# A change to a kernel

A Trainium2 kernel in raw Bass. Each change is traced through the code before it is run; then its result is given, and at the end why.

## The reference

~~~python
import numpy as np
import jax
import jax.numpy as jnp
def _softmax(x, axis=-1):
    return jax.nn.softmax(x, axis=axis)
def _gelu(x):
    return jax.nn.gelu(x, approximate=True)
def _silu(x):
    return jax.nn.silu(x)
def _sigmoid(x):
    return jax.nn.sigmoid(x)
def _layernorm(x, axis=-1, eps=1e-05):
    m = jnp.mean(x, axis=axis, keepdims=True)
    v = jnp.var(x, axis=axis, keepdims=True)
    return (x - m) / jnp.sqrt(v + eps)
def _scatter_add(tgt, idx, src, axis=0):
    return tgt.at[idx].add(src)
def _segment_sum(src, seg, n):
    return jax.ops.segment_sum(src, seg, n)
kernel_name = 'mk_cond_resid_d1_seqx_r4_6f3255'
def setup_inputs(seed: int=0):
    np.random.seed(seed)
    _w = jnp.asarray
    def _rec_inputs():
        import jax
        import jax.numpy as jnp
        _rk = jax.random.key(seed)
        x = -0.0003929 + 0.9999 * jax.random.normal(jax.random.fold_in(_rk, 1), (128, 64, 256), jnp.float32)
        _lenS = 64 - jax.random.randint(jax.random.fold_in(_rk, 7), (128,), 0, max(1, 64 // 4) + 1, jnp.int32)
        _lenS2 = 64 - jax.random.randint(jax.random.fold_in(_rk, 8), (128,), 0, max(1, 64 // 4) + 1, jnp.int32)
        itok_B_0_63 = jax.random.randint(jax.random.fold_in(_rk, 11), (128,), 0, 64, jnp.int32)
        return (x, itok_B_0_63)
    x, itok_B_0_63 = _rec_inputs()
    def _L0_cond_setup():
        import jax, jax.numpy as jnp
        import numpy as np
        NUM_CATEGORIES = 64
        INPUT_DIM = 256
        HIDDEN_DIM = 256
        B = 64
        S = 64
        key = jax.random.key(seed)
        kx, kc, kw = jax.random.split(key, 3)
        x = jax.random.normal(kx, (B, S, INPUT_DIM), dtype=jnp.float32)
        cat_ids = jax.random.randint(kc, (B,), 0, NUM_CATEGORIES, dtype=jnp.int32)
        W = 0.02 * jax.random.normal(kw, (NUM_CATEGORIES, INPUT_DIM, HIDDEN_DIM), dtype=jnp.float32)
        b = jnp.zeros((NUM_CATEGORIES, HIDDEN_DIM), dtype=jnp.float32)
        return {'x': x, 'cat_ids': cat_ids, 'W': W, 'b': b}
    _L0_cond_all = _L0_cond_setup()
    _L0_cond_in = {k: v for k, v in _L0_cond_all.items() if k in ('W', 'b')}
    del _L0_cond_all
    return {'x': x, 'itok_B_0_63': itok_B_0_63, 'L0_cond_W': _L0_cond_in['W'], 'L0_cond_b': _L0_cond_in['b']}
def reference(x, itok_B_0_63, L0_cond_W, L0_cond_b):
    import jax
    import jax.numpy as jnp
    def _L0_cond_ref(x, cat_ids, W, b):
        import jax, jax.numpy as jnp
        import numpy as np
        NUM_CATEGORIES = 64
        INPUT_DIM = 256
        HIDDEN_DIM = 256
        B = 64
        S = 64
        selected_W = W[cat_ids]
        selected_b = b[cat_ids]
        out = jnp.einsum('bsd,bdh->bsh', x, selected_W) + selected_b[:, None, :]
        return out
    x = x + _L0_cond_ref(x, itok_B_0_63, L0_cond_W, L0_cond_b)
    return x
_drawn_inputs = setup_inputs
def setup_inputs(seed=0):
    import zlib
    import numpy as np
    out = dict(_drawn_inputs(seed))
    spreads = {'L0_cond_b': (0.0, 0.1)}
    factors = {}
    for name, (base, spread) in spreads.items():
        noise = np.random.default_rng([zlib.crc32(name.encode()), seed]).standard_normal(out[name].shape)
        drawn = base * np.exp(spread * noise) if base else spread * noise
        out[name] = jnp.asarray(drawn.astype(out[name].dtype))
    for name, factor in factors.items():
        out[name] = (out[name] * factor).astype(out[name].dtype)
    return out
~~~

## The kernel

This version passes the check below.

~~~python
from contextlib import ExitStack
import concourse.bass as bass
from concourse import mybir
ALU = mybir.AluOpType
AX_X = mybir.AxisListType.X
F32 = mybir.dt.float32
I32 = mybir.dt.int32
P = 128
GROUP = 8
QUAD = 4
PAIR = 2
X_SLOTS = 4
XT_SLOTS = 2
BANKS = 4
WEIGHT_SLOTS = 8
OUT_SLOTS = 4
LOADS_IN_FLIGHT = 8
WARM_UP = (3, 5)
PLAN_STEPS = {"x": 17, "categories": 21, "out": 22, "sorted": 24}
def build_cond_residual(nc, x, cat, weights, bias, out):
    B, S, D = x.shape
    C, _, H = weights.shape
    K = D // P
    HALF = P // PAIR
    SPREAD = P // GROUP
    ROWS = S // SPREAD
    QUADS = B // QUAD
    GROUPS = B // GROUP
    PAIRS = B // PAIR
    assert B == P and S == HALF and D == H == 2 * P and SPREAD * ROWS == S
    assert WEIGHT_SLOTS == GROUP and C % LOADS_IN_FLIGHT == 0
    x_rows = x.rearrange("b (a r) d -> (b a) (r d)", r=ROWS)
    out_rows = out.rearrange("b s h -> (b s) h")
    weight_loads = weights.rearrange("c (k p) h -> c p k h", p=P)
    with ExitStack() as ctx:
        def sb(name, shape, dt=F32):
            return ctx.enter_context(nc.sbuf_tensor(name, shape, dt))
        def sem(name):
            return ctx.enter_context(nc.semaphore(name))
        w_all = sb("w_all", [P, C, K, H])
        w_slot = sb("w_slot", [P, WEIGHT_SLOTS, K, H])
        x_nat = sb("x_nat", [P, X_SLOTS, ROWS, D])
        xT = sb("xT", [P, XT_SLOTS, K, GROUP, S])
        xbT = sb("xbT", [P, XT_SLOTS, K, GROUP, S])
        out_sb = sb("out_sb", [P, OUT_SLOTS, PAIR, H])
        ident = sb("ident", [P, P])
        zeros = sb("zeros", [P, P])
        iota_free = sb("iota_free", [P, P])
        iota_part = sb("iota_part", [P, 1])
        iota_part_i = sb("iota_part_i", [P, 1], I32)
        spread_i = sb("spread_i", [P, 1], I32)
        fourth_i = sb("fourth_i", [P, 1], I32)
        low_i = sb("low_i", [P, 1], I32)
        row_in_spread = sb("row_in_spread", [P, 1])
        fourth = sb("fourth", [P, 1])
        low = sb("low", [P, 1])
        row_in_half = sb("row_in_half", [P, 1])
        x_row0 = sb("x_row0", [P, 1])
        out_row0 = sb("out_row0", [P, 1])
        cat_row_i = sb("cat_row_i", [P, B], I32)
        cat_col_i = sb("cat_col_i", [P, 1], I32)
        cat_col = sb("cat_col", [P, 1])
        key_row = sb("key_row", [P, B])
        key_col = sb("key_col", [P, 1])
        smaller = sb("smaller", [P, B])
        rank = sb("rank", [P, 1])
        at_position = sb("at_position", [P, B])
        in_category = sb("in_category", [P, C])
        place_of_partition = sb("place_of_partition", [P, GROUP, SPREAD])
        place_fraction = sb("place_fraction", [P, GROUP, SPREAD])
        group_starts = sb("group_starts", [P, GROUPS])
        started = sb("started", [P, GROUPS - 1])
        group_of = sb("group_of", [P, 1])
        rank_in_groups = sb("rank_in_groups", [P, 1])
        which_group = sb("which_group", [P, GROUPS])
        place_in_pair = sb("place_in_pair", [P, PAIR])
        which_pair = sb("which_pair", [P, PAIRS])
        x_place = sb("x_place", [P, GROUP, SPREAD])
        out_row_of = sb("out_row_of", [P, PAIR, HALF])
        x_index = sb("x_index", [P, GROUPS], I32)
        out_index = sb("out_index", [P, PAIRS], I32)
        cat_sorted = sb("cat_sorted", [1, B], I32)
        sorted_in_category = sb("sorted_in_category", [C, B])
        bias_nat = sb("bias_nat", [C, H])
        bias_sorted = sb("bias_sorted", [P, K, B])
        xt_ps = [[ctx.enter_context(nc.psum_tensor(f"xt_ps{g}{k}", [P, ROWS, GROUP, SPREAD], F32))
                  for k in range(K)] for g in range(XT_SLOTS)]
        mm_ps = [ctx.enter_context(nc.psum_tensor(f"mm_ps{r}", [P, PAIR, H], F32))
                 for r in range(BANKS)]
        last_pairs_ps = [ps for n in range(GROUP // QUAD) for ps in (
            mm_ps[(QUADS - GROUP // QUAD + n) % BANKS][:, 0, :],
            xt_ps[GROUPS % XT_SLOTS][n][:, :, :, :].rearrange("p r j a -> p (r j a)")[:, 0:H])]
        x_index_ps = mm_ps[0][:, 0, 0:GROUPS]
        out_index_ps = mm_ps[0][:, 1, 0:PAIRS]
        cat_sorted_ps = mm_ps[1][0:1, 0, 0:B]
        sorted_ps = mm_ps[2][0:C, 0, 0:B]
        bias_ps = mm_ps[3][:, 0, :].rearrange("p (k b) -> p k b", k=K)
        cats_loaded = sem("cats_loaded")
        bias_loaded = sem("bias_loaded")
        const_step = sem("const_step")
        consts_ready = sem("consts_ready")
        plan_step = sem("plan_step")
        plan_products = sem("plan_products")
        plan_read = sem("plan_read")
        w_loaded = [sem(f"w_loaded{n}") for n in range(LOADS_IN_FLIGHT)]
        w_loads_done = sem("w_loads_done")
        x_loaded = [sem(f"x_loaded{n}") for n in range(X_SLOTS)]
        halves_transposed = sem("halves_transposed")
        xT_ready = sem("xT_ready")
        xbT_ready = sem("xbT_ready")
        even_weights_ready = sem("even_weights_ready")
        odd_weights_ready = sem("odd_weights_ready")
        pairs_done = sem("pairs_done")
        quads_copied = sem("quads_copied")
        stored = [sem(f"stored{n}") for n in range(OUT_SLOTS)]
        last_group = QUADS - GROUP // QUAD
        def copies_until(q, p):
            return q + 1 if q < last_group else last_group + PAIR * (q - last_group) + p + 1
        def values(engine, table):
            tile, most = table
            return nc.values_load_multi_w_load_instructions(tile, engines=[engine], min_val=0, max_val=most)[1]
        block = ctx.enter_context(nc.Block())
        @block.sync
        def _(sp):
            sp.dma_start(cat_row_i[:, :], cat.partition_broadcast(P)).then_inc(cats_loaded, 16)
            sp.dma_start(cat_col_i[:, :], cat.rearrange("(b a) -> b a", a=1)).then_inc(cats_loaded, 16)
            def load(c):
                sp.dma_start(w_all[:, c, :, :], weight_loads[c]
                             ).then_inc(w_loaded[c % LOADS_IN_FLIGHT], 16)
            for c in range(LOADS_IN_FLIGHT):
                load(c)
                if c == 0:
                    sp.dma_start(bias_nat[:, :], bias).then_inc(bias_loaded, 16)
            for c in range(C):
                sp.wait_ge(w_loaded[c % LOADS_IN_FLIGHT], 16 * (c // LOADS_IN_FLIGHT + 1))
                sp.sem_inc(w_loads_done, 1)
                if c + LOADS_IN_FLIGHT < C:
                    load(c + LOADS_IN_FLIGHT)
        @block.gpsimd
        def _(pool):
            pool.iota(iota_free[:, :], [[1, P]], base=0, channel_multiplier=0,
                      allow_small_or_imprecise_dtypes=True).then_inc(consts_ready, 1)
            pool.iota(iota_part[:, :], [[0, 1]], base=0, channel_multiplier=1,
                      allow_small_or_imprecise_dtypes=True).then_inc(consts_ready, 1)
            pool.iota(iota_part_i[:, :], [[0, 1]], base=0, channel_multiplier=1).then_inc(consts_ready, 1)
            pool.iota(place_of_partition[:, :, :], [[1, GROUP], [0, SPREAD]], base=0, channel_multiplier=0,
                      allow_small_or_imprecise_dtypes=True).then_inc(consts_ready, 1)
            pool.iota(group_starts[:, :], [[GROUP, GROUPS]], base=0, channel_multiplier=0,
                      allow_small_or_imprecise_dtypes=True).then_inc(consts_ready, 1)
            pool.memset(zeros[:, :], 0.0).then_inc(const_step, 1)
            pool.wait_ge(const_step, 1)
            pool.affine_select(out=ident[:, :], in_=zeros[:, :], compare_op=ALU.not_equal, fill=1.0, base=0,
                               pattern=[[-1, P]], channel_multiplier=1).then_inc(consts_ready, 1)
            def gather(g):
                if g >= X_SLOTS:
                    pool.wait_ge(halves_transposed, K * (g - X_SLOTS + 1))
                pool.indirect_dma_start(
                    x_nat[:, g % X_SLOTS, :, :].rearrange("p r d -> p (r d)"), None, x_rows,
                    bass.IndirectOffsetOnAxis(ap=x_index[:, g:g + 1], axis=0)
                ).then_inc(x_loaded[g % X_SLOTS], 16)
            def scatter(q):
                for p in range(PAIR):
                    t = PAIR * q + p
                    pool.wait_ge(quads_copied, copies_until(q, p))
                    pool.indirect_dma_start(
                        out_rows, bass.IndirectOffsetOnAxis(ap=out_index[:, t:t + 1], axis=0),
                        out_sb[:, q % OUT_SLOTS, p, :], None).then_inc(stored[q % OUT_SLOTS], 16)
            pool.wait_ge(plan_read, 1)
            for g in range(X_SLOTS):
                gather(g)
            pool.wait_ge(plan_read, 2)
            for q in range(QUADS):
                g = q * QUAD // GROUP + X_SLOTS
                if q * QUAD % GROUP == 0 and g < GROUPS:
                    gather(g)
                scatter(q)
            for q in range(QUADS - OUT_SLOTS, QUADS):
                pool.wait_ge(stored[q % OUT_SLOTS], 16 * PAIR * (q // OUT_SLOTS + 1))
        def categories(engine, g, half):
            return values(engine, (cat_sorted[0:1, GROUP * g + half:GROUP * (g + 1):PAIR], C - 1))
        def copy_weights(eng, copy, c, g, p, half, ready):
            if g >= 1:
                eng.wait_ge(pairs_done, GROUP // PAIR * (g - 1) + p + 1)
            eng.wait_ge(w_loads_done, c + 1)
            copy(w_slot[:, PAIR * p + half, :, :].rearrange("p k h -> p (k h)"),
                 w_all[:, bass.ds(c, 1), :, :].rearrange("p c k h -> p (c k h)")).then_inc(ready, 1)
        @block.scalar
        def _(act):
            def x_half(g, k):
                if g >= XT_SLOTS:
                    act.wait_ge(pairs_done, GROUP // PAIR * (g - XT_SLOTS + 1))
                act.wait_ge(halves_transposed, K * g + k + 1)
                slot = g % XT_SLOTS
                nc.scalar.copy(xT[:, slot, k].rearrange("p j (r a) -> p j r a", r=ROWS),
                               xt_ps[slot][k][:, :, :, :].rearrange("p r j a -> p j r a")).then_inc(xT_ready, 1)
            def weights(g):
                for p, c in enumerate(categories(mybir.EngineType.Activation, g, 1)):
                    copy_weights(act, nc.scalar.copy, c, g, p, 1, odd_weights_ready)
            for k in range(K):
                x_half(0, k)
            act.wait_ge(plan_read, 3)
            weights(0)
            for g in range(1, GROUPS):
                for k in range(K):
                    x_half(g, k)
                weights(g)
        @block.vector
        def _(dve):
            steps = [0]
            def step(instruction):
                steps[0] += 1
                instruction.then_inc(plan_step, 1)
                dve.wait_ge(plan_step, steps[0])
            V = nc.vector
            dve.wait_ge(consts_ready, 5)
            V.tensor_single_scalar(spread_i[:, :], iota_part_i[:, :], SPREAD - 1, ALU.bitwise_and
                                   ).then_inc(plan_step, 1)
            V.tensor_scalar(fourth_i[:, :], iota_part_i[:, :], SPREAD.bit_length() - 1, ROWS - 1,
                            ALU.logical_shift_right, ALU.bitwise_and).then_inc(plan_step, 1)
            V.tensor_scalar(low_i[:, :], iota_part_i[:, :], SPREAD - 1, ROWS.bit_length() - 1,
                            ALU.bitwise_and, ALU.logical_shift_left).then_inc(plan_step, 1)
            V.tensor_scalar(place_fraction[:, :, :], place_of_partition[:, :, :], 1.0 / GROUP, None, ALU.mult
                            ).then_inc(plan_step, 1)
            V.tensor_scalar(x_row0[:, :], iota_part[:, :], float(SPREAD), None, ALU.mult).then_inc(plan_step, 1)
            V.tensor_scalar(out_row0[:, :], iota_part[:, :], float(S), None, ALU.mult).then_inc(plan_step, 1)
            steps[0] += 6
            dve.wait_ge(plan_step, steps[0])
            V.tensor_copy(row_in_spread[:, :], spread_i[:, :]).then_inc(plan_step, 1)
            V.tensor_copy(fourth[:, :], fourth_i[:, :]).then_inc(plan_step, 1)
            V.tensor_copy(low[:, :], low_i[:, :]).then_inc(plan_step, 1)
            steps[0] += 3
            dve.wait_ge(cats_loaded, 32)
            V.tensor_copy(cat_col[:, :], cat_col_i[:, :]).then_inc(plan_step, 1)
            steps[0] += 1
            V.scalar_tensor_tensor(out=key_row[:, :], in0=cat_row_i[:, :], scalar=float(B), in1=iota_free[:, :],
                                   op0=ALU.mult, op1=ALU.add).then_inc(plan_step, 1)
            steps[0] += 1
            step(V.scalar_tensor_tensor(out=key_col[:, :], in0=cat_col_i[:, :], scalar=float(B),
                                        in1=iota_part[:, :], op0=ALU.mult, op1=ALU.add))
            step(V.tensor_scalar(smaller[:, :], key_row[:, :], key_col[:, 0:1], 0.0, ALU.is_lt, ALU.add,
                                 accum_out=rank[:, 0:1]))
            V.tensor_scalar(started[:, :], group_starts[:, 1:GROUPS], rank[:, 0:1], 0.0, ALU.is_le, ALU.add,
                            accum_out=group_of[:, 0:1]).then_inc(plan_step, 1)
            V.tensor_scalar(rank_in_groups[:, :], rank[:, :], 1.0 / GROUP, None, ALU.mult
                            ).then_inc(plan_step, 1)
            steps[0] += 2
            dve.wait_ge(plan_step, steps[0])
            V.tensor_scalar(x_place[:, :, :], place_fraction[:, :, :], group_of[:, 0:1],
                            rank_in_groups[:, 0:1], ALU.add, ALU.is_equal).then_inc(plan_step, 1)
            V.tensor_scalar(which_group[:, :], iota_free[:, 0:GROUPS], group_of[:, 0:1], x_row0[:, 0:1],
                            ALU.is_equal, ALU.mult).then_inc(plan_step, 1)
            steps[0] += 2
            X_PLAN = steps[0]
            step(V.tensor_scalar(at_position[:, :], iota_free[:, :], rank[:, 0:1], None, ALU.is_equal))
            V.tensor_scalar(in_category[:, :], iota_free[:, 0:C], cat_col[:, 0:1], None, ALU.is_equal
                            ).then_inc(plan_step, 1)
            V.tensor_reduce(place_in_pair[:, :], at_position[:, :].rearrange("p (t j) -> p j t", j=PAIR),
                            AX_X, ALU.add).then_inc(plan_step, 1)
            steps[0] += 2
            step(V.tensor_reduce(which_pair[:, :], at_position[:, :].rearrange("p (t j) -> p t j", j=PAIR),
                                 AX_X, ALU.add))
            assert (X_PLAN, steps[0]) == (PLAN_STEPS["x"], PLAN_STEPS["categories"])
            dve.wait_ge(plan_products, 1)
            V.tensor_scalar(x_index[:, :], x_index_ps, row_in_spread[:, 0:1], None, ALU.add
                            ).then_inc(plan_read, 1)
            step(V.tensor_scalar(out_row_of[:, :, :],
                                 place_in_pair[:, :].unsqueeze(2).broadcast_to([P, PAIR, HALF]),
                                 out_row0[:, 0:1], None, ALU.mult))
            assert steps[0] == PLAN_STEPS["out"]
            V.tensor_tensor(row_in_half[:, :], fourth[:, :], low[:, :], ALU.add).then_inc(plan_step, 1)
            steps[0] += 1
            assert steps[0] == PLAN_STEPS["sorted"] - 1
            dve.wait_ge(plan_products, 3)
            step(V.tensor_copy(sorted_in_category[:, :], sorted_ps))
            assert steps[0] == PLAN_STEPS["sorted"]
            dve.wait_ge(plan_products, 4)
            V.tensor_scalar(out_index[:, :], out_index_ps, row_in_half[:, 0:1], None, ALU.add
                            ).then_inc(plan_read, 1)
            V.tensor_copy(cat_sorted[:, :], cat_sorted_ps).then_inc(plan_read, 1)
            dve.wait_ge(plan_products, 5)
            V.tensor_copy(bias_sorted[:, :, :], bias_ps).then_inc(plan_read, 1)
            def xb_half(g, k):
                dve.wait_ge(xT_ready, K * g + k + 1)
                slot = g % XT_SLOTS
                V.tensor_tensor(
                    xbT[:, slot, k].rearrange("p j (r a) -> p j r a", r=ROWS),
                    xt_ps[slot][k][:, :, :, :].rearrange("p r j a -> p j r a"),
                    bias_sorted[:, k, GROUP * g:GROUP * (g + 1)].unsqueeze(2).unsqueeze(3).broadcast_to(
                        [P, GROUP, ROWS, SPREAD]), ALU.add).then_inc(xbT_ready, 1)
            def slot_is_free(q):
                if q >= OUT_SLOTS:
                    dve.wait_ge(stored[q % OUT_SLOTS], 16 * PAIR * (q // OUT_SLOTS))
            def copy_out(q):
                slot_is_free(q)
                dve.wait_ge(pairs_done, PAIR * (q + 1))
                V.tensor_copy(out_sb[:, q % OUT_SLOTS, :, :], mm_ps[q % BANKS][:, :, :]).then_inc(quads_copied, 1)
            def copy_out_pairs(q):
                slot_is_free(q)
                for p in range(PAIR):
                    t = PAIR * q + p
                    dve.wait_ge(pairs_done, t + 1)
                    V.tensor_copy(out_sb[:, q % OUT_SLOTS, p, :], last_pairs_ps[t - PAIRS + GROUP // PAIR]
                                  ).then_inc(quads_copied, 1)
            dve.wait_ge(plan_read, 4)
            for k in range(K):
                xb_half(0, k)
            cs = categories(mybir.EngineType.DVE, 0, 0)
            for p in range(GROUP // PAIR):
                copy_weights(dve, V.tensor_copy, cs[p], 0, p, 0, even_weights_ready)
            for g in range(GROUPS - 1):
                for k in range(K):
                    xb_half(g + 1, k)
                cs = categories(mybir.EngineType.DVE, g + 1, 0)
                for n in range(PAIR):
                    for p in range(PAIR * n, PAIR * n + PAIR):
                        copy_weights(dve, V.tensor_copy, cs[p], g + 1, p, 0, even_weights_ready)
                    copy_out(PAIR * g + n)
            for n in range(PAIR):
                copy_out_pairs(QUADS - PAIR + n)
        @block.tensor
        def _(pe):
            T = nc.tensor
            def warm_up(times):
                for _ in range(times):
                    T.transpose(xt_ps[1][0][:, 0, :, :].rearrange("p j a -> p (j a)"), ident[:, :], ident[:, :])
            pe.wait_ge(plan_step, PLAN_STEPS["x"])
            T.matmul(x_index_ps, x_place[:, :, :].rearrange("p j a -> p (j a)"), which_group[:, :],
                     start=True, stop=True).then_inc(plan_products, 1)
            pe.wait_ge(plan_step, PLAN_STEPS["categories"])
            pe.wait_ge(consts_ready, 6)
            T.matmul(cat_sorted_ps, cat_col[:, :], at_position[:, :], start=True, stop=True
                     ).then_inc(plan_products, 1)
            T.matmul(sorted_ps, in_category[:, :], at_position[:, :], start=True, stop=True
                     ).then_inc(plan_products, 1)
            pe.wait_ge(plan_step, PLAN_STEPS["out"])
            pe.wait_ge(plan_read, 1)
            T.matmul(out_index_ps, out_row_of[:, :, :].rearrange("p j a -> p (j a)"), which_pair[:, :],
                     start=True, stop=True).then_inc(plan_products, 1)
            warm_up(WARM_UP[0])
            pe.wait_ge(plan_step, PLAN_STEPS["sorted"])
            pe.wait_ge(bias_loaded, 16)
            for k in range(K):
                last = T.matmul(bias_ps[:, k, :], bias_nat[:, k * P:(k + 1) * P], sorted_in_category[:, :],
                                start=True, stop=True)
            last.then_inc(plan_products, 1)
            def transpose_half(x_slot, slot, k):
                for r in range(ROWS):
                    last = T.transpose(xt_ps[slot][k][:, r, :, :].rearrange("p j a -> p (j a)"),
                                       x_nat[:, x_slot, r, k * P:(k + 1) * P], ident[:, :])
                last.then_inc(halves_transposed, 1)
            def group(g):
                def sums(quad, p):
                    if g == GROUPS - 1:
                        return last_pairs_ps[PAIR * quad + p]
                    return mm_ps[(GROUP // QUAD * g + quad) % BANKS][:, p, :]
                slot = g % XT_SLOTS
                if g + 1 < GROUPS:
                    pe.wait_ge(x_loaded[(g + 1) % X_SLOTS], 16 * ((g + 1) // X_SLOTS + 1))
                    for k in range(K):
                        if g + 1 >= XT_SLOTS:
                            pe.wait_ge(xbT_ready, K * (g + 1 - XT_SLOTS) + k + 1)
                        transpose_half((g + 1) % X_SLOTS, (g + 1) % XT_SLOTS, k)
                pe.wait_ge(xbT_ready, K * g + K)
                for quad in range(GROUP // QUAD):
                    q = GROUP // QUAD * g + quad
                    if q >= BANKS:
                        pe.wait_ge(quads_copied, q - BANKS + 1)
                    for p in range(PAIR):
                        j = QUAD * quad + PAIR * p
                        to = sums(quad, p)
                        for k in range(K):
                            T.matmul(to[:, k * P:(k + 1) * P],
                                     xbT[:, slot, k, j:j + PAIR, :].rearrange("p j s -> p (j s)"), ident[:, :],
                                     start=(k == 0 and (p == 0 or g == GROUPS - 1)), stop=False, is_transpose=True,
                                     skip_group_check=True)
                for pair in range(GROUP // PAIR):
                    t = GROUP // PAIR * g + pair
                    to = sums(pair // PAIR, pair % PAIR)
                    pe.wait_ge(even_weights_ready, t + 1)
                    pe.wait_ge(odd_weights_ready, t + 1)
                    for k in range(K):
                        for half in range(PAIR):
                            j = PAIR * pair + half
                            last = T.matmul(to[HALF * half:HALF * (half + 1), :],
                                            xT[:, slot, k, j, :], w_slot[:, j, k, :],
                                            start=False, stop=(k == K - 1), skip_group_check=True)
                    last.then_inc(pairs_done, 1)
            warm_up(WARM_UP[1])
            pe.wait_ge(x_loaded[0], 16)
            for k in range(K):
                transpose_half(0, 0, k)
            pe.wait_ge(plan_read, 4)
            for g in range(GROUPS):
                group(g)
_INS = ["x", "itok_B_0_63", "L0_cond_W", "L0_cond_b"]
def kernel(**inputs):
    import numpy as np
    import concourse.bacc as bacc
    from concourse.bass_utils import run_bass_kernel_spmd
    nc = bacc.Bacc("TRN2", target_bir_lowering=False, num_devices=1)
    arrays, args = {}, []
    for name in _INS:
        a = np.ascontiguousarray(inputs[name])
        arrays[f"in_{name}"] = a
        args.append(nc.dram_tensor(f"in_{name}", a.shape, mybir.dt.from_np(a.dtype), kind="ExternalInput").ap())
    shape = inputs["x"].shape
    out = nc.dram_tensor("out", shape, mybir.dt.float32, kind="ExternalOutput").ap()
    build_cond_residual(nc, *args, out)
    result = run_bass_kernel_spmd(nc, [arrays], core_ids=[0])
    return result.results[0]["out"]
~~~

## The check

Each version is built for the chip and then run in the instruction-level simulator with its race detector on. The run must end, and the outputs must be finite and agree with the reference within bounds. A version can fail by a data race, a semaphore race, a deadlock, NaN or inf, wrong values, a read of memory that it has not written, or a refusal by the build. The simulator fills memory that was never written with NaN and refuses most reads of bytes that still belong to an earlier tile.

## Change 1, to the kernel above

~~~diff
--- before.py
+++ after.py
@@ -15,6 +15,8 @@
 WEIGHT_SLOTS = 8
 OUT_SLOTS = 4
 LOADS_IN_FLIGHT = 8
+FIRST_LOADS = 6
+LAST_PAIRS = 8
 WARM_UP = (3, 5)
 PLAN_STEPS = {"x": 17, "categories": 21, "out": 22, "sorted": 24}
 def build_cond_residual(nc, x, cat, weights, bias, out):
@@ -80,6 +82,7 @@
         x_index = sb("x_index", [P, GROUPS], I32)
         out_index = sb("out_index", [P, PAIRS], I32)
         cat_sorted = sb("cat_sorted", [1, B], I32)
+        sample_sorted = sb("sample_sorted", [1, B], I32)
         sorted_in_category = sb("sorted_in_category", [C, B])
         bias_nat = sb("bias_nat", [C, H])
         bias_sorted = sb("bias_sorted", [P, K, B])
@@ -93,6 +96,7 @@
         x_index_ps = mm_ps[0][:, 0, 0:GROUPS]
         out_index_ps = mm_ps[0][:, 1, 0:PAIRS]
         cat_sorted_ps = mm_ps[1][0:1, 0, 0:B]
+        sample_sorted_ps = mm_ps[1][0:1, 1, 0:B]
         sorted_ps = mm_ps[2][0:C, 0, 0:B]
         bias_ps = mm_ps[3][:, 0, :].rearrange("p (k b) -> p k b", k=K)
         cats_loaded = sem("cats_loaded")
@@ -127,15 +131,35 @@
             def load(c):
                 sp.dma_start(w_all[:, c, :, :], weight_loads[c]
                              ).then_inc(w_loaded[c % LOADS_IN_FLIGHT], 16)
-            for c in range(LOADS_IN_FLIGHT):
+            def report(c):
+                sp.wait_ge(w_loaded[c % LOADS_IN_FLIGHT], 16 * (c // LOADS_IN_FLIGHT + 1))
+                sp.sem_inc(w_loads_done, 1)
+            for c in range(FIRST_LOADS):
                 load(c)
                 if c == 0:
                     sp.dma_start(bias_nat[:, :], bias).then_inc(bias_loaded, 16)
-            for c in range(C):
-                sp.wait_ge(w_loaded[c % LOADS_IN_FLIGHT], 16 * (c // LOADS_IN_FLIGHT + 1))
-                sp.sem_inc(w_loads_done, 1)
+            for c in range(FIRST_LOADS):
+                report(c)
+            sp.wait_ge(x_loaded[0], 16)
+            for c in range(FIRST_LOADS, FIRST_LOADS + LOADS_IN_FLIGHT):
+                load(c)
+            for c in range(FIRST_LOADS, C):
+                report(c)
                 if c + LOADS_IN_FLIGHT < C:
                     load(c + LOADS_IN_FLIGHT)
+            first_last = PAIRS - LAST_PAIRS
+            for q in range(first_last // PAIR, QUADS):
+                sp.wait_ge(plan_read, 5)
+                samples = values(mybir.EngineType.SP, (sample_sorted[0:1, QUAD * q:QUAD * (q + 1)], B - 1))
+                for p in range(PAIR):
+                    sp.wait_ge(quads_copied, copies_until(q, p))
+                    for half in range(PAIR):
+                        sp.dma_start(
+                            out[bass.ds(samples[PAIR * p + half], 1), :, :].rearrange(
+                                "b (a r) h -> (b r) a h", r=ROWS),
+                            out_sb[HALF * half:HALF * (half + 1), q % OUT_SLOTS, p, :]).then_inc(stored[q % OUT_SLOTS], 16)
+            for n in range(OUT_SLOTS):
+                sp.wait_ge(stored[n], 16 * (PAIRS + LAST_PAIRS) // OUT_SLOTS)
         @block.gpsimd
         def _(pool):
             pool.iota(iota_free[:, :], [[1, P]], base=0, channel_multiplier=0,
@@ -169,13 +193,11 @@
             for g in range(X_SLOTS):
                 gather(g)
             pool.wait_ge(plan_read, 2)
-            for q in range(QUADS):
+            for q in range(QUADS - LAST_PAIRS // PAIR):
                 g = q * QUAD // GROUP + X_SLOTS
                 if q * QUAD % GROUP == 0 and g < GROUPS:
                     gather(g)
                 scatter(q)
-            for q in range(QUADS - OUT_SLOTS, QUADS):
-                pool.wait_ge(stored[q % OUT_SLOTS], 16 * PAIR * (q // OUT_SLOTS + 1))
         def categories(engine, g, half):
             return values(engine, (cat_sorted[0:1, GROUP * g + half:GROUP * (g + 1):PAIR], C - 1))
         def copy_weights(eng, copy, c, g, p, half, ready):
@@ -193,17 +215,13 @@
                 slot = g % XT_SLOTS
                 nc.scalar.copy(xT[:, slot, k].rearrange("p j (r a) -> p j r a", r=ROWS),
                                xt_ps[slot][k][:, :, :, :].rearrange("p r j a -> p j r a")).then_inc(xT_ready, 1)
-            def weights(g):
-                for p, c in enumerate(categories(mybir.EngineType.Activation, g, 1)):
-                    copy_weights(act, nc.scalar.copy, c, g, p, 1, odd_weights_ready)
-            for k in range(K):
-                x_half(0, k)
             act.wait_ge(plan_read, 3)
-            weights(0)
-            for g in range(1, GROUPS):
+            for g in range(GROUPS):
+                cs = categories(mybir.EngineType.Activation, g, 1)
                 for k in range(K):
                     x_half(g, k)
-                weights(g)
+                for p in range(GROUP // PAIR):
+                    copy_weights(act, nc.scalar.copy, cs[p], g, p, 1, odd_weights_ready)
         @block.vector
         def _(dve):
             steps = [0]
@@ -279,6 +297,8 @@
             V.tensor_copy(cat_sorted[:, :], cat_sorted_ps).then_inc(plan_read, 1)
             dve.wait_ge(plan_products, 5)
             V.tensor_copy(bias_sorted[:, :, :], bias_ps).then_inc(plan_read, 1)
+            dve.wait_ge(plan_products, 6)
+            V.tensor_copy(sample_sorted[:, :], sample_sorted_ps).then_inc(plan_read, 1)
             def xb_half(g, k):
                 dve.wait_ge(xT_ready, K * g + k + 1)
                 slot = g % XT_SLOTS
@@ -301,16 +321,16 @@
                     dve.wait_ge(pairs_done, t + 1)
                     V.tensor_copy(out_sb[:, q % OUT_SLOTS, p, :], last_pairs_ps[t - PAIRS + GROUP // PAIR]
                                   ).then_inc(quads_copied, 1)
-            dve.wait_ge(plan_read, 4)
-            for k in range(K):
-                xb_half(0, k)
+            dve.wait_ge(plan_read, 5)
             cs = categories(mybir.EngineType.DVE, 0, 0)
             for p in range(GROUP // PAIR):
                 copy_weights(dve, V.tensor_copy, cs[p], 0, p, 0, even_weights_ready)
+            for k in range(K):
+                xb_half(0, k)
             for g in range(GROUPS - 1):
+                cs = categories(mybir.EngineType.DVE, g + 1, 0)
                 for k in range(K):
                     xb_half(g + 1, k)
-                cs = categories(mybir.EngineType.DVE, g + 1, 0)
                 for n in range(PAIR):
                     for p in range(PAIR * n, PAIR * n + PAIR):
                         copy_weights(dve, V.tensor_copy, cs[p], g + 1, p, 0, even_weights_ready)
@@ -343,6 +363,8 @@
                 last = T.matmul(bias_ps[:, k, :], bias_nat[:, k * P:(k + 1) * P], sorted_in_category[:, :],
                                 start=True, stop=True)
             last.then_inc(plan_products, 1)
+            T.matmul(sample_sorted_ps, iota_part[:, :], at_position[:, :], start=True, stop=True
+                     ).then_inc(plan_products, 1)
             def transpose_half(x_slot, slot, k):
                 for r in range(ROWS):
                     last = T.transpose(xt_ps[slot][k][:, r, :, :].rearrange("p j a -> p (j a)"),
@@ -389,7 +411,7 @@
             pe.wait_ge(x_loaded[0], 16)
             for k in range(K):
                 transpose_half(0, 0, k)
-            pe.wait_ge(plan_read, 4)
+            pe.wait_ge(plan_read, 5)
             for g in range(GROUPS):
                 group(g)
 _INS = ["x", "itok_B_0_63", "L0_cond_W", "L0_cond_b"]
~~~

### Trace

1. The hunks, in order.
   - Constants: `FIRST_LOADS = 6`, `LAST_PAIRS = 8`.
   - Buffer `sample_sorted`, [1,128] int32.
   - PSUM view `sample_sorted_ps = mm_ps[1][0:1, 1, 0:B]`.
   - SP: loads split 6 then 8 around a wait on `x_loaded[0]`; new stores for the last quads, incrementing `stored`; final waits on `stored`.
   - Pool: scatter stops before the last 4 quads; its final waits go.
   - ACT: categories are read before the x halves, with `plan_read` 3 now ahead of group 0's halves.
   - DVE: waits `plan_products` 6, copies `sample_sorted` (5th `plan_read`); weights of group 0 move before its xb halves; categories are read earlier.
   - PE: one more matmul (6th `plan_products`); the start wait becomes `plan_read` 5.

2. Space. `sample_sorted` adds 512 bytes per partition. The large buffers are w_all 131072, w_slot 16384, x_nat 16384, xT 8192, xbT 8192 and out_sb 8192, or 188416 in all; the small ones come to about 10 KiB. The limit of about 208 KiB is well clear. PSUM gains no tensor.

3. SP loads. Does any `w_loaded` semaphore carry two loads at once? Loads 0..5 use semaphores 0..5 and are reported before more are issued. Loads 6, 7 use 6, 7; loads 8..13 use 0..5, whose first 16 has been waited for. `report(6)` waits for 16 on semaphore 6, then load(14) reuses it. A middle trip: c = 30 waits for 64 on semaphore 6, then load(38). Last: c = 55 issues load(63), and c = 56..63 only report. Each semaphore holds one load in flight, and `w_loads_done` reaches 64.

4. `sp.wait_ge(x_loaded[0], 16)`. Can gather(4) help meet it? gather(4) waits for `halves_transposed` ≥ 2, which comes after PE's own wait for `x_loaded[0]` ≥ 16, so the first gather is complete by then. Can it hang? gather(0) needs `plan_read` 1, which depends on the category loads and DVE planning, not on weights 6 and up. It closes.

5. `stored`. Quads 0..27 go through the pool: 7 quads per slot, 2 DMAs each, 224 per slot. SP handles q = 28..31 (`first_last` = 56, 56 // 2 = 28): 4 DMAs per quad, 64. The total is 288, and the final wait is 16 * 72 // 4 = 288. DVE's slot reuse at q = 28..31 waits for 32 * 7 = 224, met by pool stores alone, since SP's stores of that quad wait on `quads_copied`, which follows DVE's wait. `copies_until` gives 29, 30, then 31, 32 for q = 30 and 33, 34 for q = 31; the total of copies is 30 + 4 = 34. The removed pool waits are covered by the 288 waits.

6. Store layout. `row_in_half` is `fourth + low`: half-partition 16r + a holds row 4a + r. SP's destination view iterates r, then a, then h over [4,16,256], while the source is [64,256] in partition order. The order agrees. The two sides split their dims differently; both have 16384 elements, and the source takes its partitions from dim 0. The printed lines do not show whether the builder demands equal shapes. The register index is bounded by `B - 1` and names one sample per store, each at a sorted place that no scatter takes, so rows do not overlap the scatters' rows.

7. Sample plan values. `iota_part` times `at_position` sums the sample number at each sorted place, an integer up to 127. Both operands are ready: PE waited for `consts_ready` 6 and the categories step. SP reads `sample_sorted` after `plan_read` 5, DVE's last plan copy.

8. ACT and DVE order. ACT's group 0 now waits for `plan_read` 3, which DVE posts without needing ACT. DVE copies even weights of group 0 (needing `w_loads_done`) before xb halves; PE needs both before its pairs. SP's loads do not depend on PE pairs until the closing stores, after all reports. For g ≥ 1, ACT still does x halves then weights, and DVE xb halves then weights. No cycle.

9. The new matmul and bank 1. `mm_ps[1]` is [128,2,256] fp32, exactly 2 KiB, one bank. `cat_sorted_ps` is its columns 0..127 of partition 0, and `sample_sorted_ps` is columns 256..383 of the same partition. The bytes are disjoint, but the bank and quadrant are shared. DVE's read is `V.tensor_copy(cat_sorted[:, :], cat_sorted_ps).then_inc(plan_read, 1)`, the third `plan_read`. Is PE's new write ordered after it?

10. PE's waits up to that matmul: `plan_step` 17 and 21, `consts_ready` 6, `plan_step` 22, `plan_read` 1, `plan_step` 24, `bias_loaded` 16. The 24th plan step is DVE's copy of `sorted_ps`, which comes before DVE's `out_index` op and its `cat_sorted` copy. So PE may run the two bias matmuls into bank 3 and go straight on to the sample matmul, while DVE, released by `plan_products` 4, performs the `out_index` op and then the `cat_sorted` copy. The wait for `plan_read` 5 comes only before the groups, too late. DVE's `plan_products` 6 orders only its later read.

11. Does disjoint-column use save it? The Trainium skill's PSUM page says a TensorE write and a VectorE read of one bank and quadrant at once raise a collision, even at disjoint columns, and a colliding reader mostly gets wrong data. The kernel respects this elsewhere: `pe.wait_ge(plan_read, 1)` guards `out_index_ps` beside `x_index_ps` in bank 0, and `last_pairs_ps` gives each final pair its own bank. Here no counterpart line exists. The timing is close too: two bias matmuls on one side, one small DVE op on the other. If bias arrives late the read finishes first, but nothing enforces that.

12. Other neighbours. The bias matmuls in bank 3 are read after `plan_products` 5; the groups' writes to the mm banks follow `plan_read` 5, hence DVE's sample read. Those are ordered.

13. Weighing. Load, store and semaphore counts hold, and no deadlock appears. The unordered pair is PE's sample matmul against DVE's `cat_sorted` read in bank 1. The expectation is a reported PSUM bank conflict; it would be missed only if the detector compared bytes alone or just the observed timing. The unequal store shapes are a lesser build risk.

Verdict before the run: it fails with a data race (chance of passing: 22 in 100).

### Result

The version failed with a data race.

~~~text
PsumBankConflict: PSUM bank conflict (core 0): DVE READ(mm_ps1) and the earlier PE WRITE(mm_ps1) both use PSUM bank 5, partitions 0-31, and nothing orders them: the earlier instruction is PE instruction #10 and engine DVE is only synchronized with PE instructions through #4.
Prior Instruction I-3694 :  PE Matmult out=[dt.float32@mm_ps1_set+256:[[512, 1], [1, 128]]] in=[dt.float32@at_position_set:[[128, 128], [1, 128]], dt.float32@iota_part_set:[[1, 128], [1, 1]]] start_tensor_calc=True stop_tensor_calc=True tile_size=(128, 32) tile_position=(0, 0)  update:S[plan_products]++1
Current Instruction I-2218 : DVE TensorCopy out=[dt.int32@cat_sorted_set:[[128, 1], [1, 128]]] in=[dt.float32@mm_ps1_set:[[512, 1], [1, 128]]]  update:S[plan_read]++1
~~~

## Trying a fix

Steps 9 to 11 found this fault. The message's PE instruction #10 is the sample matmul, writing `mm_ps1` from offset 256; the unordered DVE read is the `cat_sorted` copy at offset 0. Bank 5 holds both, and DVE is synchronized only through PE #4. Bank 2's plan read is already ordered by `plan_step` 24.

~~~diff
--- before.py
+++ after.py
@@ -97,5 +97,5 @@
         out_index_ps = mm_ps[0][:, 1, 0:PAIRS]
         cat_sorted_ps = mm_ps[1][0:1, 0, 0:B]
-        sample_sorted_ps = mm_ps[1][0:1, 1, 0:B]
+        sample_sorted_ps = mm_ps[2][0:1, 1, 0:B]
         sorted_ps = mm_ps[2][0:C, 0, 0:B]
         bias_ps = mm_ps[3][:, 0, :].rearrange("p (k b) -> p k b", k=K)
~~~

In `mm_ps[2]` the only earlier plan read is the copy of `sorted_ps`, plan step 24, which PE awaits before the bias matmuls and so before the sample matmul. DVE's sample read follows `plan_products` 6, and the groups write after `plan_read` 5. No count or space total changes, and no wait is added. The remaining risk is a fault in the new SP stores, which the early stop could have hidden; their counts of 224 and 288 hold. Chance of passing: 86 in 100.

The patched version stopped with an error in the simulator.

~~~text
RuntimeError: Attempt to update semaphore #127 stored0 but it's being used by a software dma
~~~

### A second try, on top of the first

The first try's cause held: the bank conflict is gone, and a fault that it hid now shows. The message says that semaphore `stored0` was to be updated while a software DMA uses it. The pool's scatters, issued from GpSimd, increment `stored[q % OUT_SLOTS]` for quads 0 to 27. The change's closing SP stores, which are hardware DMAs, increment the same semaphores; q = 28 is the first, and 28 % 4 picks `stored0`. That the scatters have already landed does not free it. All four slots repeat the slip. The repair must keep the two kinds apart, so SP gets its own `last_stored`. Its 4 quads of 4 stores bring 16 * 16 = 256. The pool's 56 scatters leave 14 per slot, or 224. SP must await both. No other printed semaphore is incremented by DMAs of both kinds.

~~~diff
--- before.py
+++ after.py
@@ -118,4 +118,5 @@
         quads_copied = sem("quads_copied")
         stored = [sem(f"stored{n}") for n in range(OUT_SLOTS)]
+        last_stored = sem("last_stored")
         last_group = QUADS - GROUP // QUAD
         def copies_until(q, p):
@@ -158,7 +159,8 @@
                             out[bass.ds(samples[PAIR * p + half], 1), :, :].rearrange(
                                 "b (a r) h -> (b r) a h", r=ROWS),
-                            out_sb[HALF * half:HALF * (half + 1), q % OUT_SLOTS, p, :]).then_inc(stored[q % OUT_SLOTS], 16)
+                            out_sb[HALF * half:HALF * (half + 1), q % OUT_SLOTS, p, :]).then_inc(last_stored, 16)
             for n in range(OUT_SLOTS):
-                sp.wait_ge(stored[n], 16 * (PAIRS + LAST_PAIRS) // OUT_SLOTS)
+                sp.wait_ge(stored[n], 16 * (PAIRS - LAST_PAIRS) // OUT_SLOTS)
+            sp.wait_ge(last_stored, 16 * PAIR * LAST_PAIRS)
         @block.gpsimd
         def _(pool):
~~~

Only SP stores now increment `last_stored`, and only pool scatters increment `stored`, so the refused update cannot recur. DVE's last slot waits ask for 224, which the scatters alone supply, and no out slot is reused after SP's stores, so one semaphore awaited at its full 256 suffices. The unequal shapes of store source and destination and the sample index have perhaps not been exercised yet; they are the main remaining risk. Chance of passing: 87 in 100.

The patched version passed the check.

The run confirms that the check passes with `sample_sorted_ps` in the bank of `mm_ps[2]` and a separate `last_stored`; the first try's "Bank 2" means that tensor's bank, since the message numbers the bank of `mm_ps[1]` as 5; the patched version was not run on a chip. Together the edits cure both faults, add no order between PE and DVE, and give up no part of the change. "SP must await both" is too strong: Pool could await its scatters itself, as before the change. The single `last_stored` cannot tell slots apart, which suffices while no slot is reused.

## Why change 1 failed

The deciding rule, in the message and on the Trainium skill's PSUM page, is ordering by bank and 32-partition quadrant, not by bytes. Before the change `mm_ps[1]` held one plan result, and the groups' writes to it came after `pe.wait_ge(plan_read, 4)`, past its read. The new matmul came before any such wait.

The second fault has its own rule: in the simulator, a semaphore cannot also be incremented by hardware DMAs while a software DMA uses it. DMAs issued from Pool are software DMAs and those issued from SP are hardware DMAs, so matching totals do not make one semaphore usable by both. Before the change only Pool's scatters incremented `stored`; DVE only waited on it.

On a chip, the page reports a collision error and mostly wrong read data, even at disjoint columns, whenever the accesses overlap. The overlap itself is not run.

The trace in hindsight. The forecast of a bank conflict was right. Steps 9 to 11 decided it: the shared bank, the 24th plan step preceding the `cat_sorted` copy, and the collision rule for disjoint columns.

Step 5 counted `stored` rightly, with 224 from Pool, 64 from SP and 288 in all per slot, but did not ask whether Pool's and SP's DMAs may increment one semaphore. The bank conflict stopped the first run before that could show. The patched version awaits 224 on each `stored` semaphore and 256 on `last_stored`.

The store shapes doubted in step 6 are settled for this check: the patched version keeps them and passes. It also keeps the SP wait on `x_loaded[0]` of step 4.

To carry over. When a change puts a second matmul result into unused columns of a PSUM bank, check that PE's write is ordered, before or after, against every other engine's read or write of that bank and quadrant; a semaphore step that the reader posts before its read does not put the write after that read. When a change moves some DMAs from Pool to SP, check that they do not increment a semaphore that Pool's DMAs use, even if the totals match.
